# A change to a kernel

A Trainium2 kernel in raw Bass. Each change is traced through the code before it is run; then its result is given, and at the end why.

## The inputs

The reference program's inputs, by name, type and shape:

~~~text
L0_attn_x: float32 [4, 1024, 128]
L0_attn_Wqkv: float32 [128, 384]
L0_attn_Wo: float32 [128, 128]
L0_attn_conv_w: float32 [128, 7]
L0_ffn_gate_W: float32 [128, 8]
L0_ffn_W1: float32 [8, 128, 64]
L0_ffn_b1: float32 [8, 64]
L0_ffn_W2: float32 [8, 64, 128]
L0_ffn_b2: float32 [8, 128]
L0_ffn_Ws1: float32 [128, 64]
L0_ffn_bs1: float32 [64]
L0_ffn_Ws2: float32 [64, 128]
L0_ffn_bs2: float32 [128]
L0_ffn_route_scale: float32 []
~~~

## The kernel

This version passes the check below. Parts that the changes do not touch are left out, as marked.

~~~python
from contextlib import ExitStack
import numpy as np
import concourse.bass as bass
from concourse import mybir
F32 = mybir.dt.float32
BF16 = mybir.dt.bfloat16
ALU = mybir.AluOpType
ACT = mybir.ActivationFunctionType
AX_X = mybir.AxisListType.X
P = 128
HEADS = 8
HD = P // HEADS
TAPS = 7
EXPERTS = 8
HID = 64
T = 1024
NT = T // P
HALF = 512
TPH = HALF // P
EPS = 1e-5
BIG = 3.0e38
PRE = 512
VPRE = 64
LOW = -1
TERMS = [128, 512, 256, 0, 1, 2, 4, 8, 16, 32, 64, LOW]
NM = len(TERMS)
M_LOW = TERMS.index(LOW)
M_128 = TERMS.index(128)
M_TILES = TERMS.index(512)
M_SHIFT = TERMS.index(1)
SHIFTS = TERMS[M_SHIFT:M_LOW]
# ... lines 32 to 38 stand in the diff
CH = 5
N_DMA = 16
SHIFT_ROWS = 112
N_SHIFT_DMA = 16 * sum(3 if P - off > SHIFT_ROWS else 2 for off in SHIFTS)
N_PSA_FULL, N_PSA_FREE = 16, 14
PSA_V_TOK, PSA_FK_TOK, PSA_SCORES, PSA_SCORES_T, PSA_X, PSA_K, PSA_Q, PSA_V = range(8)
PSA_AHEAD = 2 * 4
N_PRODUCTS = (4, 8, 11)
# ... lines 47 to 53 stand in the diff
N_GATE_STEPS = 24
LAST_BANKS = (0, 1, 2, 3, 0, 1, 2, 0)
LAST_GATE_STEPS = (12, 15, 18, 21)
def upto(b, per_batch, n):
    return b * per_batch + n
def filled(b, use, half):
    return upto(b, N_PSA_FULL, PSA_AHEAD + 2 * use + half + 1)
def psF_bank(u, use):
    return upto(u, N_FRONT + N_HIDDEN, use) % 2
def freed(b, use, half):
    return upto(b, N_PSA_FREE, PSA_AHEAD + 2 * (use - (use > PSA_SCORES_T)) + half + 1)
class Chain:
    def __init__(self, sem, per_batch):
        self.sem, self.per_batch = sem, per_batch
    def start(self, eng, b):
        self.eng, self.b, self.n = eng, b, 0
    def __call__(self, ins):
        self.n += 1
        ins.then_inc(self.sem, 1)
        self.eng.wait_ge(self.sem, upto(self.b, self.per_batch, self.n))
    def done(self):
        assert self.n == self.per_batch, (self.n, self.per_batch)
def block_kernel(nc, x, Wqkv, Wo, conv_w, gate_W, W1, b1, W2, b2, Ws1, bs1, Ws2, bs2, route_scale, out):
    B = x.shape[0]
    x_tok = x.rearrange("b (j p) c -> b p j c", p=P)
    out_tok = out.rearrange("b (j p) c -> b p j c", p=P)
    with ExitStack() as ctx:
# ... lines 81 to 84 left out
        def sem(name):
            return ctx.enter_context(nc.semaphore(name))
        ctx.enter_context(nc.allow_non_contiguous_dma(reason="small bias vectors"))
        ident = sb("ident", [P, P])
# ... lines 89 to 97 left out
        neg_half = sb("neg_half", [P, NT])
        wqkv = sb("wqkv", [P, 3 * P])
        wo = sb("wo", [P, P])
        cw = sb("cw", [P, TAPS])
# ... lines 102 to 107 left out
        x_in = sb("x_in", [P, NT, P])
        x_res = sb("x_res", [P, NT, P])
        xn = sb("xn", [P, NT, P])
        x2 = sb("x2", [P, NT, P])
        xn3 = sb("xn3", [P, NT, P])
        fk_tok = sb("fk_tok", [P, NT, P])
# ... lines 114 to 117 left out
        var1, rstd1, nmr1 = sb("var1", [P, NT]), sb("rstd1", [P, NT]), sb("nmr1", [P, NT])
# ... lines 119 to 128 left out
        xnT = [sb(f"xnT{i}", [P, T]) for i in range(2)]
        kT = sb("kT", [P, PRE + T])
        vT = sb("vT", [P, VPRE + T])
        qT = sb("qT", [P, T])
# ... lines 133 to 136 left out
        prods = sb("prods", [P, 2 * QUADS, T])
        convT = [sb(f"convT{i}", [P, T]) for i in range(2)]
        tapT = [sb(f"tapT{i}", [P, T]) for i in range(3)]
# ... lines 140 to 146 left out
        x3T = sb("x3T", [P, T])
        gate_shared = sb("gate_shared", [P, T])
# ... lines 149 to 153 left out
        hid = sb("hid", [P, CH, T])
        y_out = sb("y_out", [P, NT, P])
        psA = psum("psA", [P, 2, HALF])
        psG = psum("psG", [P, 2, HALF])
        psH = psum("psH", [P, HALF])
        psY = psum("psY", [P, HALF])
        psF = psum("psF", [P, 2, HALF])
        wqkv_ld, conv_ld, wo_ld, ffn_ld = sem("wqkv_ld"), sem("conv_ld"), sem("wo_ld"), sem("ffn_ld")
        x_in_ld, x_res_ld, out_stored = sem("x_in_ld"), sem("x_res_ld"), [sem(f"out_stored{h}") for h in range(2)]
        pool_set, zeros_set, consts_ready = sem("pool_set"), sem("zeros_set"), sem("consts_ready")
        ident_ready = sem("ident_ready")
        w_zeroed, w_means, w_centred = sem("w_zeroed"), sem("w_means"), sem("w_centred")
        stats1 = sem("stats1")
        bn_done = sem("bn_done")
        first_step, first_var = sem("first_step"), sem("first_var")
        first_rstd, first_normed = sem("first_rstd"), sem("first_normed")
        ln1_ready, ln2_ready, ln3_ready, ln4_ready = sem("ln1_ready"), sem("ln2_ready"), sem("ln3_ready"), sem("ln4_ready")
        ln1_step, ln2_step, ln3_step, ln4_step = sem("ln1_step"), sem("ln2_step"), sem("ln3_step"), sem("ln4_step")
        xn_ready = sem("xn_ready")
        psA_full, psA_free, scores_read = sem("psA_full"), sem("psA_free"), sem("scores_read")
        k_feat, q_feat = sem("k_feat"), sem("q_feat")
        fk_ready, fq_ready = sem("fk_ready"), sem("fq_ready")
        kv_summed, kv_ready = sem("kv_summed"), sem("kv_ready")
        prod_ready, group_summed = sem("prod_ready"), sem("group_summed")
        logit_ready, prob_ready, softmax_step = sem("logit_ready"), sem("prob_ready"), sem("softmax_step")
# ... lines 179 to 185 stand in the diff
        hidden_full, hidden_free = sem("hidden_full"), sem("hidden_free")
        gates_turned, shared_ready = sem("gates_turned"), sem("shared_ready")
        gate_spread, gated = sem("gate_spread"), sem("gated")
        gate_step, gT_ready, experts_summed = sem("gate_step"), sem("gT_ready"), sem("experts_summed")
        ss4_ready, out_scaled = sem("ss4_ready"), sem("out_scaled")
# ... lines 191 to 206 stand in the diff
            if u < 2 * B - 1:
                return psF[:, psF_bank(u, use), :]
            return psY[:] if use == C4 else psH[:]
# ... lines 210 to 221 left out
        def output_tile(u, n):
            return (psH if u == 2 * B - 1 and n >= TPH // 2 else outputs(u))[:, bass.ts(n, P)]
        def end_parts(u):
            return [range(0, TPH // 2), range(TPH // 2, TPH)] if u == 2 * B - 1 else [range(TPH)]
        def turned_gates(u):
            return (psG[0:24, 1, :] if u < 2 * B - 1 else psH[0:24, :]).bitcast(BF16)[:, 0:HALF]
# ... lines 228 to 234 stand in the diff
            sp.dma_start(x_res[:], x_tok[0]).then_inc(x_res_ld, 16)
            sp.wait_ge(w_zeroed, 2)
            sp.dma_start(w1[:, 0:EXPERTS * HID].rearrange("d (e h) -> d e h", e=EXPERTS),
                         W1.rearrange("e d h -> d e h")).then_inc(ffn_ld, 16)
            sp.dma_start(w1[:, 4 * P:4 * P + EXPERTS], gate_W).then_inc(ffn_ld, 16)
            sp.dma_start(w1[:, 4 * P + HID:5 * P], Ws1).then_inc(ffn_ld, 16)
            sp.dma_start(w2[:, 0:4, :], W2.rearrange("(c e) h n -> (e h) c n", e=2)).then_inc(ffn_ld, 16)
            for part in range(3):
                sp.dma_start(w2[8 * part:8 * part + 8, 4, :], b2).then_inc(ffn_ld, 16)
            sp.dma_start(w2[24:25, 4, :], bs2.rearrange("(a n) -> a n", a=1)).then_inc(ffn_ld, 16)
            sp.dma_start(w2[HID:P, 4, :], Ws2).then_inc(ffn_ld, 16)
            sp.dma_start(b1c[:], b1.rearrange("(c e) h -> (e h) c", e=2)).then_inc(ffn_ld, 16)
# ... lines 247 to 253 stand in the diff
                sp.dma_start(x_res[:], x_tok[b]).then_inc(x_res_ld, 16)
            def shift_v(b):
                sp.wait_ge(psA_free, freed(b, PSA_V_TOK, 1))
                for n, off in enumerate(SHIFTS):
                    rows = min(SHIFT_ROWS, P - off)
                    sp.dma_start(v_shift[off:off + rows, n], v_tok[0:rows]).then_inc(v_shifted, 16)
                    if off + rows < P:
                        sp.dma_start(v_shift[off + rows:P, n], v_tok[rows:P - off]).then_inc(v_shifted, 16)
                    sp.dma_start(v_shift[0:off, n, 1:NT], v_tok[P - off:P, 0:NT - 1]).then_inc(v_shifted, 16)
            def store(u):
                for part in end_parts(u):
                    sp.wait_ge(out_ready[u % 2], upto(u // 2, TPH, part[-1] + 1))
                    tiles = slice(u % 2 * TPH + part[0], u % 2 * TPH + part[-1] + 1)
                    sp.dma_start(out_tok[u // 2][:, tiles], y_out[:, tiles]).then_inc(out_stored[u % 2], 16)
# ... lines 268 to 283 left out
        def _(pool):
# ... lines 285 to 294 left out
            def constants():
# ... lines 296 to 309 left out
                nc.gpsimd.memset(vT[:, 0:VPRE], 0.0).then_inc(consts_ready, 1)
            def more_constants():
                for m, off in enumerate(TERMS):
# ... lines 313 to 315 left out
                    else:
                        nc.gpsimd.affine_select(out=v, in_=v, compare_op=ALU.is_ge, fill=-BIG, base=-off,
                                                pattern=[[P, NT], [0, HEADS]], channel_multiplier=1)
                for n, off in enumerate(SHIFTS):
# ... lines 320 to 325 stand in the diff
                                            pattern=[[-2, 4], [-1, 2], [0, HID]],
                                            channel_multiplier=1).then_inc(pool_set, 1)
                    pool.wait_ge(pool_set, 4 + part)
                nc.gpsimd.memset(neg_half[0:1, 0:1], -0.5).then_inc(consts_ready, 1)
            def rstd_of(var, src, scale, rstd, step, value, cols):
                nc.gpsimd.tensor_scalar(var[:, cols], src, scale, EPS, ALU.mult, ALU.add).then_inc(step, 1)
                pool.wait_ge(step, value)
                return nc.gpsimd.tensor_tensor(rstd[:, cols], var[:, cols], neg_half[:, cols], ALU.pow)
            def first_rstds():
                for half in range(2):
                    cols = slice(half * TPH, (half + 1) * TPH)
# ... lines 337 to 366 left out
            def ln2(u):
                pool.wait_ge(ss2_ready, u + 1)
                cols = slice(u % 2 * TPH, (u % 2 + 1) * TPH)
                rstd_of(var2, ss2[:, cols], 1.0 / P, rstd2, ln2_step, u + 1, cols).then_inc(ln2_ready, 1)
            def ln3(u):
                pool.wait_ge(ss3_ready, u + 1)
                cols = slice(u % 2 * TPH, (u % 2 + 1) * TPH)
                rstd_of(var3, ss3[:, cols], 1.0 / P, rstd3, ln3_step, upto(u, 2, 1), cols).then_inc(ln3_step, 1)
                pool.wait_ge(ln3_step, upto(u, 2, 2))
                nc.gpsimd.tensor_tensor(nmr3[:, cols], neg_mean[:, u // 2 % 3, cols], rstd3[:, cols],
                                        ALU.mult).then_inc(ln3_ready, 1)
            def ln4(u):
                if u == 2 * B - 1:
                    pool.wait_ge(out_ready[1], upto(B - 1, TPH, 0))
                for i, part in enumerate(end_parts(u)):
                    pool.wait_ge(ss4_ready, u + 1 + i)
                    cols = slice(u % 2 * TPH + part[0], u % 2 * TPH + part[-1] + 1)
                    rstd_of(var4, ss4[:, cols], 1.0 / P, rstd4, ln4_step, u + 1 + i, cols).then_inc(ln4_ready, 1)
            def add_residual(u):
                tiles = slice(0, TPH)
                pool.wait_ge(out_scaled, u // 2 + 1)
                nc.gpsimd.tensor_tensor(y_out[:, tiles, :], y_out[:, tiles, :], x2[:, tiles, :],
                                        ALU.add).then_inc(out_ready[0], TPH)
# ... lines 390 to 395 stand in the diff
                if ffn:
                    ln2(u1)
                if 2 <= b < B:
                    ln4(u0 - 1)
                if attn and b:
# ... lines 401 to 403 left out
                if ffn and attn:
                    ln3(u1)
                if attn and b:
                    sum_taps_third(b)
# ... lines 408 to 413 stand in the diff
                    sum_taps_first(b + 1)
                if attn:
                    ln3(2 * b)
                if not attn:
# ... lines 418 to 422 left out
        def _(act):
            def copy(dst, src):
                return nc.scalar.activation(dst, src, ACT.Copy)
            def evacuate(b, use, half, dst):
# ... lines 427 to 440 stand in the diff
                for half in range(2):
                    evacuate(b - 1, PSA_X, half, xnT[b % 2][:, bass.ts(half, HALF)])
            def evacuate_k(b):
                for half in range(2):
                    evacuate(b - 1, PSA_K, half, kT[:, PRE + half * HALF:PRE + (half + 1) * HALF])
            def evacuate_q(b):
                for half in range(2):
                    evacuate(b - 1, PSA_Q, half, qT[:, bass.ts(half, HALF)])
            def evacuate_v(b):
                for half in range(2):
                    evacuate(b - 1, PSA_V, half, vT[:, VPRE + half * HALF:VPRE + (half + 1) * HALF])
            def scale_taps(b, taps):
                for tap in taps:
# ... lines 454 to 461 stand in the diff
                        act.wait_ge(fk_ready, upto(b, 1, 1))
                    elif tap == 5:
                        act.wait_ge(fq_ready, upto(b, 1, 1))
                    elif tap == 6:
# ... lines 466 to 477 stand in the diff
            def token_major_v(b):
                act.wait_ge(terms_ready, upto(b, NT, 0))
                for half in range(2):
# ... lines 481 to 487 stand in the diff
            def exponentials(b):
                act.wait_ge(logit_ready, upto(b, 1, 1))
                nc.scalar.activation(prob[:], prob[:], ACT.Exp, scale=float(HD) ** -0.5).then_inc(prob_ready, 1)
# ... lines 491 to 494 left out
            def norm2(u):
                act.wait_ge(y_ready, u + 1)
                for n, j in enumerate(unit_tiles(u)):
                    last = nc.scalar.activation(squares[:, j, :], attended(u % 2)[:, bass.ts(n, P)], ACT.Square,
                                                accum_out=ss2[:, j:j + 1])
                last.then_inc(ss2_ready, 1)
            def norm3_squares(u):
                for n, j in enumerate(unit_tiles(u)):
                    act.wait_ge(x2_ready, upto(u, TPH, n + 1))
                    last = nc.scalar.activation(squares[:, j, :], x2_of(u)[:, j, :], ACT.Square,
                                                bias=neg_mean[:, u // 2 % 3, j:j + 1], accum_out=ss3[:, j:j + 1])
                last.then_inc(ss3_ready, 1)
            def normalise3(u):
                act.wait_ge(ln3_ready, u + 1)
                for j in unit_tiles(u):
                    last = nc.scalar.activation(xn3[:, j, :], x2_of(u)[:, j, :], ACT.Identity, bias=nmr3[:, j:j + 1],
                                                scale=rstd3[:, j:j + 1])
# ... lines 512 to 523 left out
            def hidden(u, chunks):
                if u == 0:
                    act.wait_ge(ffn_ld, N_FFN_LD)
                for c in chunks:
                    act.wait_ge(hidden_full, upto(u, N_HIDDEN, c + 1))
                    nc.scalar.activation(hid[:, c, half_cols(u)], hidden_bank(u, c), ACT.Gelu,
                                         bias=b1c[:, c:c + 1]).then_inc(hidden_free, 1)
            def shared_hidden(u):
                nc.scalar.activation(hid[HID:P, 4, half_cols(u)], gate_shared[HID:P, half_cols(u)], ACT.Gelu,
                                     bias=bs1c[HID:P, :]).then_inc(shared_ready, 1)
# ... lines 534 to 539 left out
            def norm4(u):
# ... lines 541 to 543 left out
                for i, part in enumerate(end_parts(u)):
                    act.wait_ge(experts_summed, u + 1 + i)
                    for n in part:
                        j = unit_tiles(u)[n]
                        last = nc.scalar.activation(kept[:, n, :], output_tile(u, n), ACT.Square,
                                                    accum_out=ss4[:, j:j + 1])
                    last.then_inc(ss4_ready, 1)
            def scale_outputs(u):
                if u >= 2:
                    act.wait_ge(out_stored[0], upto(u // 2, N_DMA, 0))
                act.wait_ge(ln4_ready, u + 1)
                for j in range(TPH):
# ... lines 556 to 575 stand in the diff
                        gate_logits(u0)
                    if b:
                        scale_taps(b, range(5, TAPS))
                    if ffn:
                        norm3_squares(u1)
                        hidden(u0, range(0, 2))
# ... lines 582 to 589 stand in the diff
                        shared_hidden(u0)
                        gates_expert_major(u0)
                        gate_rows(u0)
                        evacuate_x3(u1)
# ... lines 594 to 599 stand in the diff
                    if ffn:
                        hidden(u1, range(0, 2))
                    if ffn:
                        norm4(u0)
                    if more:
# ... lines 605 to 607 left out
                    if ffn:
                        hidden(u1, range(2, 4))
                        shared_hidden(u1)
# ... lines 611 to 617 stand in the diff
                        nc.scalar.activation(table_load[:], neg_half[:, 0:1], ACT.Exp)
                        norm2(2 * b + 1)
                        normalise3(2 * b)
                    if more:
                        evacuate_v(b + 1)
# ... lines 623 to 651 left out
        def _(dve):
            nc.vector.memset(w1[:, 4 * P:5 * P], 0.0).then_inc(w_zeroed, 1)
            nc.vector.memset(w2[:, 4, :], 0.0).then_inc(w_zeroed, 1)
            nc.vector.memset(hid[0:32, 4, :], 1.0)
# ... lines 656 to 664 stand in the diff
                        last = nc.vector.bn_stats(bn[:, j, :], x_in[:, j, :])
                    first_chain(last)
                    for j in tiles:
                        last = nc.vector.bn_aggr(mv[:, j, :], bn[:, j, :])
                    first_chain(last)
                    nc.vector.tensor_scalar(var1[:, cols], mv[:, cols, 1], EPS, None, ALU.add).then_inc(first_var, 1)
                for half in range(2):
                    cols = slice(half * TPH, (half + 1) * TPH)
                    dve.wait_ge(first_rstd, half + 1)
# ... lines 674 to 685 stand in the diff
                dve.wait_ge(bn_done, upto(b - 1, 1, 1))
                for j in range(NT):
                    last = nc.vector.bn_aggr(mv[:, j, :], bn[:, j, :])
                last.then_inc(stats1, 1)
            def centre_weights():
                dve.wait_ge(consts_ready, 1)
                nc.vector.tensor_copy(identb[:], ident[:])
                dve.wait_ge(wo_ld, 16)
                nc.vector.tensor_reduce(row_mean[:, 0:1], wo[:], AX_X, ALU.add)
                dve.wait_ge(ffn_ld, N_FFN_LD)
                nc.vector.tensor_reduce(row_mean[:, 1:1 + CH], w2[:], AX_X, ALU.add).then_inc(w_means, 1)
                dve.wait_ge(w_means, 1)
                nc.vector.tensor_scalar(row_mean[:], row_mean[:], 1.0 / P, None, ALU.mult).then_inc(w_means, 1)
                dve.wait_ge(w_means, 2)
                nc.vector.tensor_scalar(wo[:], wo[:], row_mean[:, 0:1], None, ALU.subtract)
                nc.vector.tensor_tensor(w2[:], w2[:], row_mean[:, 1:1 + CH].unsqueeze(2).to_broadcast([P, CH, P]),
                                        ALU.subtract).then_inc(w_centred, 1)
            def key_features(b):
                dve.wait_ge(k_feat, upto(b, 1, 1))
                nc.vector.scalar_tensor_tensor(out=fkT[:], in0=kexp[:], scalar=1.0, in1=fkT[:], op0=ALU.min,
                                               op1=ALU.add, accum_out=ksum[:]).then_inc(fk_ready, 1)
            def query_features(b):
                dve.wait_ge(q_feat, upto(b, 1, 1))
# ... lines 709 to 723 stand in the diff
                nc.vector.tensor_scalar(ksum_sel[:, 16:16 + HEADS], head_sel[:], ksum[:], None, ALU.mult)
                beside(0)
                dve.wait_ge(kv_summed, upto(b, 1, 1))
                nc.vector.tensor_tensor(kv[:], psY[:, 0:P], head_mask[:], ALU.mult).then_inc(kv_ready, 1)
                beside(1)
            def softmax_logits(b):
                dve.wait_ge(psA_full, filled(b, PSA_SCORES_T, 1))
# ... lines 731 to 753 left out
            def weigh_low(b):
                dve.wait_ge(low_ready, upto(b, 1, 1))
                for half, src in enumerate((psH, psY)):
                    tiles = slice(half * TPH, (half + 1) * TPH)
# ... lines 758 to 762 left out
            def weigh(b, j, beside):
# ... lines 764 to 768 left out
                def term(m0, m1, src):
                    w = prob[:, j, m0:m1, :].unsqueeze(3).to_broadcast([P, m1 - m0, HEADS, HD])
                    dst = terms[:, j % TERM_BUFS, m0:m1, :].rearrange("p m (h d) -> p m h d", d=HD)
# ... lines 772 to 778 left out
                    term(M_128, M_128 + 1, v_tok[:, j - 1:j, :])
# ... lines 780 to 801 stand in the diff
                b, half = u // 2, u % 2
                dve.wait_ge(x_res_ld, upto(b, N_DMA, 16))
# ... lines 804 to 806 left out
                for j in range(half * TPH, (half + 1) * TPH):
                    nc.vector.scalar_tensor_tensor(out=x2_of(u)[:, j, :], in0=attended(half)[:, bass.ts(j % TPH, P)],
                                                   scalar=rstd2[:, j:j + 1],
                                                   in1=x_res[:, j, :], op0=ALU.mult, op1=ALU.add).then_inc(x2_ready, 1)
                    beside(j % TPH)
            def gates(u, steps):
# ... lines 813 to 815 left out
                tt, ts, red = nc.vector.tensor_tensor, nc.vector.tensor_scalar, nc.vector.tensor_reduce
                rec, copy = nc.vector.reciprocal, nc.vector.tensor_copy
# ... lines 818 to 876 left out
            def gate_hidden(u, chunks):
                cols = bass.ts(u % 2, HALF)
# ... lines 879 to 884 left out
            def finish(u):
                if u >= 2:
                    dve.wait_ge(out_stored[u % 2], upto(u // 2, N_DMA, 0))
                for i, part in enumerate(end_parts(u)):
                    dve.wait_ge(ln4_ready, u + 1 + i)
                    for n in part:
                        j = u % 2 * TPH + n
                        nc.vector.scalar_tensor_tensor(out=y_out[:, j, :], in0=output_tile(u, n), scalar=rstd4[:, j:j + 1],
                                                       in1=x2_of(u)[:, j, :], op0=ALU.mult,
                                                       op1=ALU.add).then_inc(out_ready[u % 2], 1)
            first_norm()
            dve.wait_ge(consts_ready, 1)
            dve.wait_ge(zeros_set, 1)
            for b in range(B + 1):
                attn, ffn, more = b < B, b >= 1, b < B - 1
                u0, u1 = 2 * b - 2, 2 * b - 1
# ... lines 901 to 914 stand in the diff
                            gates(u, (first + n,))
                    return beside
                if attn and not more:
                    products(b, 2)
                if attn and b >= 2:
# ... lines 920 to 922 left out
                if more:
                    products(b, 2, gate_step_of(u0, 0))
# ... lines 925 to 938 stand in the diff
                    weigh_low(b)
# ... lines 940 to 966 left out
        def _(pe):
            def claim_psA(b, use, half):
# ... lines 969 to 986 stand in the diff
                for half in range(2):
                    claim_psA(b, use, half)
# ... lines 989 to 996 stand in the diff
                project(b - 1, PSA_Q, 0)
            def project_v(b):
                project(b - 1, PSA_V, 2)
            def token_major_v(b):
                turn(b, PSA_V_TOK, lambda j: vT[:, VPRE + j * P:VPRE + (j + 1) * P])
            def token_major_fk(b):
                pe.wait_ge(fk_ready, upto(b, 1, 1))
                turn(b, PSA_FK_TOK, lambda j: fkT[:, bass.ts(j, P)])
            def linear_state(b, first):
                if not first:
                    pe.wait_ge(x2_ready, upto(b, NT, -TPH))
                pe.wait_ge(psA_free, freed(b, PSA_FK_TOK, 1))
                for j in range(NT):
                    ins = pe.matmul(psY[:, 0:P], fk_tok[:, j, :], v_tok[:, j, :], start=(j == 0), stop=(j == NT - 1))
# ... lines 1011 to 1016 stand in the diff
                for half in range(2):
                    if s == 0:
                        claim_psA(b, PSA_SCORES, half)
                    cols = bass.ts(half, HALF)
                    for q in range(QUADS):
                        off = TERMS[SLOTS * q + s]
                        none = off == 512 and half == 0
                        if none:
                            continue
                        low = off == LOW
                        ins = pe.matmul(psA[32 * q:32 * q + 32, half, :], ksum_sel[:] if low else slot_sel[:, s, :],
                                        fqT[:, cols] if low else prods[:, QUADS * (s % 2) + q, cols],
                                        start=(s == 0), stop=(s == 2))
                    if s == 2:
                        ins.then_inc(psA_full, 1)
                if s < 2:
                    ins.then_inc(group_summed, 1)
            def turn_scores(b):
                turn(b, PSA_SCORES_T, lambda j: scoresT[:, bass.ts(j, P)])
            def low(b):
# ... lines 1037 to 1039 left out
                for j in range(NT):
                    dst = (psY if j // TPH else psH)[:, bass.ts(j % TPH, P)]
# ... lines 1042 to 1111 left out
            def gates_expert_major(u):
# ... lines 1113 to 1115 left out
                dst = turned_gates(u)
                for n in range(TPH):
                    ins = pe.transpose(dst[:, bass.ts(n, P)], gparts[:, n].rearrange("p a e -> p (a e)"), identb[:])
# ... lines 1119 to 1124 stand in the diff
                        pe.wait_ge(gT_ready, u + 1)
                    if c >= 2 or u == 2 * B - 1:
                        pe.wait_ge(gated, upto(u, 4, c - 1))
                    pe.matmul(psG[:, c % 2, :], gate_sel[:, c, :], gT[:, u % 2, :], start=True, stop=True).then_inc(gate_spread, 1)
            def experts_out(u, tiles=range(TPH)):
# ... lines 1130 to 1144 left out
            def keep_busy(n, bank=psH):
                for k in range(n):
                    pe.transpose(bank[:, bass.ts(k % TPH, P)], ident[:], ident[:])
            pe.wait_ge(ident_ready, 1)
# ... lines 1149 to 1176 stand in the diff
                    turn_scores(b)
                    if ffn:
# ... lines 1179 to 1192 left out
                    if more:
                        project_k(b + 1)
                    if ffn:
                        hidden(u1, range(0, 2))
                    if b == 0:
# ... lines 1198 to 1203 stand in the diff
                                hidden(u1, range(2, 4))
                            if j == 4:
# ... lines 1206 to 1270 left out
~~~

## The check

Each version is built for the chip and then run in the instruction-level simulator with its race detector on. The run must end, and the outputs must be finite and agree with the reference within bounds. A version can fail by a data race, a semaphore race, a deadlock, NaN or inf, wrong values, a read of memory that it has not written, or a refusal by the build. The simulator fills memory that was never written with NaN and refuses most reads of bytes that still belong to an earlier tile.

## Change 1, to the kernel above

~~~diff
--- before.py
+++ after.py
@@ -32,7 +32,9 @@
 NV = M_LOW
 SLOTS, QUADS = 3, 4
 TERM_BUFS = 4
-WARM_UP = 28
+WARM_UP = 20
+FIRST_FILL_SUM, FIRST_FILL_TERMS = 20, 24
+POOL_PRODUCTS = ((0, 3), (1, 3), (2, 2))
 FILL_SUM = 12
 FILL_FRONT = 5
 FILL_X3, FILL_C4, FILL_LOGITS = 10, 4, 8
@@ -47,7 +49,6 @@
 N_SOFTMAX_STEPS = 5
 N_FIRST_STEPS = 4
 N_SUMS, N_SIDE = 4, 2
-N_CONV_STEPS = TAPS
 N_FRONT = 3
 N_HIDDEN = 4
 X3, C4, LOGITS = range(N_FRONT)
@@ -179,7 +180,8 @@
         v_shifted, low_ready, low_used = sem("v_shifted"), sem("low_ready"), sem("low_used")
         terms_ready, terms_summed = sem("terms_ready"), sem("terms_summed")
         tap_scaled, sums_added, side_added = sem("tap_scaled"), sem("sums_added"), sem("side_added")
-        conv_step = sem("conv_step")
+        first_ld, first_xn = [sem(f"first_ld{h}") for h in range(2)], [sem(f"first_xn{h}") for h in range(2)]
+        first_turned, first_products, first_taps, first_added = sem("first_turned"), sem("first_products"), sem("first_taps"), sem("first_added")
         hT_ready, y_ready = sem("hT_ready"), sem("y_ready")
         ss2_ready, x2_ready, ss3_ready, xn3_ready = sem("ss2_ready"), sem("x2_ready"), sem("ss3_ready"), sem("xn3_ready")
         front_full, front_free = sem("front_full"), sem("front_free")
@@ -191,16 +193,21 @@
         out_ready = [sem(f"out_ready{h}") for h in range(2)]
         softmax_chain = Chain(softmax_step, N_SOFTMAX_STEPS)
         first_chain = Chain(first_step, N_FIRST_STEPS)
-        conv_chain = Chain(conv_step, N_CONV_STEPS)
         def bank(tile):
             return tile // TPH, bass.ts(tile % TPH, P)
+        def first_bank(use, half):
+            return {PSA_K: psA, PSA_Q: psF, PSA_V: psG, PSA_FK_TOK: psF}[use][:, half, :]
+        def first_count(use, half):
+            return 7 + half if use == PSA_V else 3 + 2 * half + (use == PSA_Q)
+        def first_tap(tap):
+            return (convT[0][:], tapT[0][:], tapT[1][:], tapT[2][:], gate_shared[:], x3T[:], hid[:, 0, :])[tap]
         def tap_home(b, tap):
             return (convT[b % 2], tapT[0], tapT[1], tapT[2], kexp, qexp, tapT[0])[tap][:]
-        def product(eng, s, q):
+        def product(eng, s, q, t0=0, t1=T):
             off = TERMS[SLOTS * q + s]
-            t0 = HALF if off == 512 else 0
-            return eng.tensor_tensor(prods[:, QUADS * (s % 2) + q, t0:T], qT[:, t0:T],
-                                     kT[:, PRE - off + t0:PRE - off + T], ALU.mult)
+            t0 = max(t0, HALF if off == 512 else 0)
+            return eng.tensor_tensor(prods[:, QUADS * (s % 2) + q, t0:t1], qT[:, t0:t1],
+                                     kT[:, PRE - off + t0:PRE - off + t1], ALU.mult)
         def x2_of(u):
             return x2[:] if u < 2 * B - 2 else qexp[:].rearrange("p (j c) -> p j c", c=P)
         def front(u, use):
@@ -228,7 +235,9 @@
         block = ctx.enter_context(nc.Block())
         @block.sync
         def _(sp):
-            sp.dma_start(x_in[:], x_tok[0]).then_inc(x_in_ld, 16)
+            for half in range(2):
+                tiles = slice(half * TPH, (half + 1) * TPH)
+                sp.dma_start(x_in[:, tiles], x_tok[0][:, tiles]).then_inc(first_ld[half], 16)
             sp.dma_start(wqkv[:], Wqkv).then_inc(wqkv_ld, 16)
             sp.dma_start(cw[:], conv_w).then_inc(conv_ld, 16)
             sp.dma_start(wo[:], Wo).then_inc(wo_ld, 16)
@@ -247,7 +256,11 @@
             sp.dma_start(bs1c[HID:P, :], bs1.rearrange("(h a) -> h a", a=1)).then_inc(ffn_ld, 16)
             sp.dma_start(rscale[:], route_scale.rearrange("(a n) -> a n", a=1).to_broadcast([P, 1])).then_inc(ffn_ld, 16)
             def load_next(b):
-                sp.wait_ge(xn_ready, upto(b, NT, NT))
+                if b:
+                    sp.wait_ge(xn_ready, upto(b - 1, NT, NT))
+                else:
+                    sp.wait_ge(first_xn[0], 1)
+                    sp.wait_ge(first_xn[1], 1)
                 sp.dma_start(x_in[:], x_tok[b + 1]).then_inc(x_in_ld, 16)
             def load_residual(b):
                 sp.wait_ge(x2_ready, upto(b, NT, 0))
@@ -320,6 +333,22 @@
                     nc.gpsimd.memset(v_shift[0:off, n, 0, :], 0.0)
                 for e in range(EXPERTS):
                     nc.gpsimd.memset(first_pref[:, :, e:e + 1], float(EXPERTS - e))
+                nc.gpsimd.memset(neg_half[0:1, 0:1], -0.5).then_inc(consts_ready, 1)
+            def first_pool_products():
+                pool.wait_ge(psA_free, freed(-1, PSA_Q, 1))
+                for s, q in POOL_PRODUCTS:
+                    if s == 2:
+                        pool.wait_ge(group_summed, 1)
+                    product(nc.gpsimd, s, q).then_inc(first_products, 1)
+            def first_conv(half):
+                cols = bass.ts(half, HALF)
+                for tap in range(1, TAPS):
+                    pool.wait_ge(first_taps, tap + 1)
+                    if tap > 1:
+                        pool.wait_ge(first_added, (TAPS - 1) * half + tap - 1)
+                    nc.gpsimd.tensor_tensor(convT[0][:, cols], convT[0][:, cols], first_tap(tap)[:, cols],
+                                            ALU.add).then_inc(first_added, 1)
+            def gate_constants():
                 for part in range(3):
                     v = gate_sel[:].rearrange("r c (a n) -> r c a n", a=2)
                     nc.gpsimd.affine_select(out=v, in_=v, compare_op=ALU.not_equal, fill=1.0, base=-EXPERTS * part,
@@ -390,6 +419,8 @@
             first_rstds()
             constants()
             more_constants()
+            first_pool_products()
+            gate_constants()
             for b in range(B + 1):
                 attn, ffn, more = b < B, b >= 1, b < B - 1
                 u0, u1 = 2 * b - 2, 2 * b - 1
@@ -408,6 +439,9 @@
                 if ffn and attn:
                     ln4(u0)
                     add_residual(u0)
+                if b == 0:
+                    first_conv(0)
+                    first_conv(1)
                 if attn:
                     ln2(2 * b)
                 if more:
@@ -427,14 +461,34 @@
                 act.wait_ge(psA_full, filled(b, use, half))
                 copy(dst, psA[:, half, :]).then_inc(psA_free, 1)
             def normalise1(b, tiles=range(NT)):
-                if b:
-                    act.wait_ge(ln1_ready, upto(b - 1, 1, 1))
-                    act.wait_ge(psA_free, freed(b - 2, PSA_X, 1))
+                act.wait_ge(ln1_ready, upto(b - 1, 1, 1))
+                act.wait_ge(psA_free, freed(b - 2, PSA_X, 1))
                 for j in tiles:
-                    if b == 0 and j % TPH == 0:
-                        act.wait_ge(first_normed, j // TPH + 1)
                     nc.scalar.activation(xn[:, j, :], x_in[:, j, :], ACT.Identity, bias=nmr1[:, j:j + 1],
                                          scale=rstd1[:, j:j + 1]).then_inc(xn_ready, 1)
+            def first_normalise():
+                act.wait_ge(first_normed, 1)
+                for j in range(TPH):
+                    last = nc.scalar.activation(xn[:, j, :], x_in[:, j, :], ACT.Identity, bias=nmr1[:, j:j + 1],
+                                                scale=rstd1[:, j:j + 1])
+                last.then_inc(first_xn[0], 1)
+            def first_evacuate(use, half, dst):
+                act.wait_ge(psA_full, first_count(use, half))
+                copy(dst, first_bank(use, half)).then_inc(psA_free, 3 if (use, half) == (PSA_K, 0) else 1)
+            def first_evacuations():
+                for half in range(2):
+                    first_evacuate(PSA_K, half, kT[:, PRE + half * HALF:PRE + (half + 1) * HALF])
+                    first_evacuate(PSA_Q, half, qT[:, bass.ts(half, HALF)])
+                for half in range(2):
+                    first_evacuate(PSA_V, half, vT[:, VPRE + half * HALF:VPRE + (half + 1) * HALF])
+            def scale_first_taps(taps):
+                for tap in taps:
+                    if tap == 0:
+                        act.wait_ge(psA_free, freed(-1, PSA_V, 1))
+                        act.wait_ge(conv_ld, 16)
+                        act.wait_ge(consts_ready, 1)
+                    nc.scalar.activation(first_tap(tap), vT[:, VPRE - tap:VPRE - tap + T], ACT.Copy,
+                                         scale=cw[:, TAPS - 1 - tap:TAPS - tap]).then_inc(first_taps, 1)
             def evacuate_x(b):
                 if b >= 2:
                     act.wait_ge(y_ready, upto(b - 1, 2, 0))
@@ -454,8 +508,7 @@
                     if tap == 0:
                         act.wait_ge(psA_free, freed(b - 1, PSA_V, 1))
                         if b == 1:
-                            act.wait_ge(conv_ld, 16)
-                            act.wait_ge(consts_ready, 1)
+                            act.wait_ge(first_added, 2 * (TAPS - 1))
                         else:
                             act.wait_ge(hT_ready, upto(b - 1, 2, 0))
                     elif tap == 4:
@@ -466,12 +519,13 @@
                         act.wait_ge(sums_added, N_DMA * upto(b - 1, N_SUMS, 1))
                     nc.scalar.activation(tap_home(b, tap), vT[:, VPRE - tap:VPRE - tap + T], ACT.Copy,
                                          scale=cw[:, TAPS - 1 - tap:TAPS - tap]).then_inc(tap_scaled, 1)
-            def features(b):
+            def key_parts(b):
                 act.wait_ge(psA_free, freed(b - 1, PSA_Q, 1))
                 if b >= 2:
                     act.wait_ge(sums_added, N_DMA * upto(b - 1, N_SUMS, 0))
                 nc.scalar.activation(kexp[:], kT[:, PRE:PRE + T], ACT.Exp)
                 nc.scalar.activation(fkT[:], kT[:, PRE:PRE + T], ACT.Relu).then_inc(k_feat, 1)
+            def query_parts(b):
                 nc.scalar.activation(qexp[:], qT[:], ACT.Exp)
                 act.wait_ge(low_used, b)
                 nc.scalar.activation(fqT[:], qT[:], ACT.Relu).then_inc(q_feat, 1)
@@ -481,7 +535,9 @@
                     evacuate(b, PSA_V_TOK, half, v_tok[:, half * TPH:(half + 1) * TPH, :].rearrange("p j c -> p (j c)"))
             def token_major_fk(b):
                 for half in range(2):
-                    evacuate(b, PSA_FK_TOK, half, fk_tok[:, half * TPH:(half + 1) * TPH, :].rearrange("p j c -> p (j c)"))
+                    act.wait_ge(psA_full, filled(b, PSA_FK_TOK, half))
+                    copy(fk_tok[:, half * TPH:(half + 1) * TPH, :].rearrange("p j c -> p (j c)"),
+                         psA[:, half, :] if b else first_bank(PSA_FK_TOK, half)).then_inc(psA_free, 1)
             def scores(b):
                 for half in range(2):
                     evacuate(b, PSA_SCORES, half, scoresT[:, bass.ts(half, HALF)])
@@ -556,20 +612,17 @@
                     last = nc.scalar.activation(y_out[:, j, :], outputs(u)[:, bass.ts(j, P)], ACT.Copy,
                                                 scale=rstd4[:, j:j + 1])
                 last.then_inc(out_scaled, 1)
-            normalise1(0)
-            act.wait_ge(psA_free, freed(-1, PSA_X, 1))
-            evacuate_k(0)
-            evacuate_q(0)
-            features(0)
-            evacuate_v(0)
+            first_normalise()
+            first_evacuations()
+            key_parts(0)
+            token_major_v(0)
+            query_parts(0)
+            token_major_fk(0)
+            scale_first_taps(range(0, 4))
             for b in range(B + 1):
                 attn, ffn, more = b < B, b >= 1, b < B - 1
                 u0, u1 = 2 * b - 2, 2 * b - 1
                 if attn:
-                    if b == 0:
-                        token_major_v(b)
-                    if b == 0:
-                        token_major_fk(b)
                     if ffn:
                         evacuate_x3(u0)
                     if ffn:
@@ -582,8 +635,10 @@
                     if more and b:
                         normalise1(b + 1, range(0, TPH))
                     scores(b)
-                    if more:
-                        normalise1(b + 1, range(TPH if b else 0, NT))
+                    if b == 0:
+                        scale_first_taps(range(4, TAPS))
+                    if more and b:
+                        normalise1(b + 1, range(TPH, NT))
                     if ffn:
                         normalise3(u1)
                         hidden(u0, range(2, 4))
@@ -594,6 +649,8 @@
                     exponentials(b)
                     if ffn:
                         gate_logits(u1)
+                    if b == 0:
+                        normalise1(b + 1)
                     if more:
                         evacuate_x(b + 1)
                         evacuate_k(b + 1)
@@ -611,7 +668,8 @@
                         gates_expert_major(u1)
                         gate_rows(u1)
                     if more:
-                        features(b + 1)
+                        key_parts(b + 1)
+                        query_parts(b + 1)
                     norm2(2 * b)
                     if not more:
                         norm3_squares(2 * b)
@@ -656,9 +714,9 @@
             nc.vector.memset(hid[32:HID, 4, :], 0.0)
             nc.vector.memset(ksum_sel[:], 0.0).then_inc(zeros_set, 1)
             def first_norm():
-                dve.wait_ge(x_in_ld, N_DMA)
                 first_chain.start(dve, 0)
                 for half in range(2):
+                    dve.wait_ge(first_ld[half], N_DMA)
                     tiles = range(half * TPH, (half + 1) * TPH)
                     cols = slice(half * TPH, (half + 1) * TPH)
                     for j in tiles:
@@ -674,12 +732,17 @@
                     nc.vector.scalar_tensor_tensor(out=nmr1[:, cols], in0=mv[:, cols, 0], scalar=-1.0,
                                                    in1=rstd1[:, cols], op0=ALU.mult,
                                                    op1=ALU.mult).then_inc(first_normed, 1)
+                dve.wait_ge(first_normed, 2)
+                for j in range(TPH, NT):
+                    last = nc.vector.tensor_scalar(xn[:, j, :], x_in[:, j, :], rstd1[:, j:j + 1], nmr1[:, j:j + 1],
+                                                   ALU.mult, ALU.add)
+                last.then_inc(first_xn[1], 1)
                 nc.vector.tensor_scalar(neg_mean[:, 0, :], mv[:, :, 0], -1.0, None, ALU.mult)
                 for half in range(2):
                     dve.wait_ge(psA_full, filled(-1, PSA_X, half))
-                    nc.vector.tensor_copy(xnT[0][:, bass.ts(half, HALF)], psA[:, half, :]).then_inc(psA_free, 1)
+                    nc.vector.tensor_copy(xnT[0][:, bass.ts(half, HALF)], psA[:, half, :]).then_inc(first_turned, 1)
             def stats(b):
-                dve.wait_ge(x_in_ld, upto(b, N_DMA, N_DMA))
+                dve.wait_ge(x_in_ld, upto(b, N_DMA, 0))
                 for j in range(NT):
                     last = nc.vector.bn_stats(bn[:, j, :], x_in[:, j, :])
                 last.then_inc(bn_done, 1)
@@ -709,15 +772,21 @@
                 nc.vector.scalar_tensor_tensor(out=fqT[:], in0=qexp[:], scalar=1.0, in1=fqT[:], op0=ALU.min,
                                                op1=ALU.add).then_inc(fq_ready, 1)
             def products(b, s, beside=lambda n: None):
-                if s == 0:
+                if s == 0 and b:
                     dve.wait_ge(psA_free, freed(b - 1, PSA_Q, 1))
                 if s == 1:
                     dve.wait_ge(y_ready, upto(b, 2, 0))
                 if s == 2:
                     dve.wait_ge(group_summed, upto(b, 2, 1))
-                mine = [q for q in range(QUADS) if TERMS[SLOTS * q + s] != LOW]
+                mine = [q for q in range(QUADS) if TERMS[SLOTS * q + s] != LOW and (b or (s, q) not in POOL_PRODUCTS)]
+                if b == 0 and s == 0:
+                    dve.wait_ge(psA_free, first_count(PSA_Q, 0))
+                    for q in mine:
+                        product(nc.vector, s, q, 0, HALF)
+                    dve.wait_ge(psA_free, first_count(PSA_Q, 1))
                 for n, q in enumerate(mine):
-                    product(nc.vector, s, q).then_inc(prod_ready, 1)
+                    ins = product(nc.vector, s, q, HALF if b == 0 and s == 0 else 0, T)
+                    ins.then_inc(prod_ready, 2 if b == 0 and q == mine[-1] else 1)
                     beside(n)
             def linear_state(b, beside):
                 dve.wait_ge(fk_ready, upto(b, 1, 1))
@@ -780,22 +849,12 @@
                 beside(1)
                 term(M_SHIFT, M_LOW, v_shift[:, :, j, :]).then_inc(terms_ready, 1)
                 beside(2)
-            def first_conv(shifts):
-                if 0 in shifts:
-                    dve.wait_ge(psA_free, freed(-1, PSA_V, 1))
-                    dve.wait_ge(conv_ld, N_DMA)
-                    conv_chain.start(dve, 0)
-                for shift in shifts:
-                    v, w = vT[:, VPRE - shift:VPRE - shift + T], cw[:, TAPS - 1 - shift:TAPS - shift]
-                    if shift == 0:
-                        conv_chain(nc.vector.tensor_scalar(convT[0][:], v, w, None, ALU.mult))
-                    else:
-                        conv_chain(nc.vector.scalar_tensor_tensor(out=convT[0][:], in0=v, scalar=w, in1=convT[0][:],
-                                                                  op0=ALU.mult, op1=ALU.add))
             def add_conv(b, half):
                 dve.wait_ge(terms_summed, upto(b, NT, TPH * (half + 1)))
                 if b:
                     dve.wait_ge(sums_added, N_DMA * upto(b - 1, N_SUMS, N_SUMS))
+                else:
+                    dve.wait_ge(first_added, (TAPS - 1) * (half + 1))
                 cols = bass.ts(half, HALF)
                 nc.vector.tensor_tensor(hT[:, cols], psH[:], convT[b % 2][:, cols], ALU.add).then_inc(hT_ready, 1)
             def residual(u, beside=lambda n: None):
@@ -901,14 +960,13 @@
                 if attn:
                     products(b, 0)
                     if b == 0:
+                        products(b, 1)
                         key_features(0)
                     query_features(b)
-                    if more:
+                    if more and b:
                         stats(b + 1)
-                if b == 0:
-                    centre_weights()
-                if attn:
-                    products(b, 1)
+                    if b:
+                        products(b, 1)
                 def gate_step_of(u, first):
                     def beside(n):
                         if attn and ffn:
@@ -925,14 +983,12 @@
                 if attn:
                     linear_state(b, gate_step_of(u0, 3 if more else 0))
                     if b == 0:
+                        stats(b + 1)
+                        centre_weights()
                         dve.wait_ge(consts_ready, 2)
                     if ffn:
                         gates(u0, range(5 if more else 2, 24))
-                    if b == 0:
-                        first_conv(range(0, 4))
                     softmax_logits(b)
-                    if b == 0:
-                        first_conv(range(4, TAPS))
                     if ffn:
                         gate_hidden(u0, range(0, 4))
                     softmax_weights(b)
@@ -969,18 +1025,24 @@
                 if use == PSA_X:
                     if b >= 0:
                         pe.wait_ge(scores_read, upto(b, 2, half + 1))
+                elif use == PSA_SCORES and b == 0:
+                    pe.wait_ge(psA_free, freed(b, PSA_V_TOK, half))
                 elif use == PSA_V_TOK:
                     pe.wait_ge(psA_free, freed(b - 1, PSA_V, half))
                 else:
                     pe.wait_ge(psA_free, freed(b, use - 1, half))
-            def turn(b, use, src, later_half=None):
+            def turn(b, use, src):
                 for j in range(NT):
                     h, cols = bank(j)
-                    if j == TPH and later_half:
-                        pe.wait_ge(*later_half)
-                    if j % TPH == 0:
-                        claim_psA(b, use, h)
-                    ins = pe.transpose(psA[:, h, cols], src(j), ident[:])
+                    if j % TPH == 0 and use == PSA_X and b < 0:
+                        pe.wait_ge(first_xn[h], 1)
+                    if b == 0 and use == PSA_FK_TOK:
+                        dst = first_bank(use, h)
+                    else:
+                        dst = psA[:, h, :]
+                        if j % TPH == 0:
+                            claim_psA(b, use, h)
+                    ins = pe.transpose(dst[:, cols], src(j), ident[:])
                     if j % TPH == TPH - 1:
                         ins.then_inc(psA_full, 1)
             def project(b, use, part):
@@ -989,8 +1051,20 @@
                     pe.matmul(psA[:, half, :], wqkv[:, bass.ts(part, P)], xnT[(b + 1) % 2][:, bass.ts(half, HALF)],
                               start=True, stop=True).then_inc(psA_full, 1)
             def turn_x(b):
-                pe.wait_ge(xn_ready, upto(b, NT, TPH if b == 0 else NT))
-                turn(b - 1, PSA_X, lambda j: xn[:, j, :], later_half=(xn_ready, NT) if b == 0 else None)
+                if b:
+                    pe.wait_ge(xn_ready, upto(b - 1, NT, NT))
+                turn(b - 1, PSA_X, lambda j: xn[:, j, :])
+            def first_projection(use, part, half):
+                ins = pe.matmul(first_bank(use, half), wqkv[:, bass.ts(part, P)], xnT[0][:, bass.ts(half, HALF)],
+                                start=True, stop=True)
+                ins.then_inc(psA_full, 1)
+            def first_projections():
+                for half in range(2):
+                    pe.wait_ge(first_turned, half + 1)
+                    first_projection(PSA_K, 1, half)
+                    first_projection(PSA_Q, 0, half)
+                for half in range(2):
+                    first_projection(PSA_V, 2, half)
             def project_k(b):
                 project(b - 1, PSA_K, 1)
             def project_q(b):
@@ -1011,6 +1085,8 @@
                 ins.then_inc(kv_summed, 1)
             def sum_heads(b, s):
                 pe.wait_ge(prod_ready, upto(b, N_PRODUCTS[2], N_PRODUCTS[s]))
+                if b == 0:
+                    pe.wait_ge(first_products, s + 1)
                 if s == 2:
                     pe.wait_ge(fq_ready, upto(b, 1, 1))
                     pe.wait_ge(kv_ready, upto(b, 1, 1))
@@ -1119,6 +1195,8 @@
                 ins.then_inc(gates_turned, 1)
             def spread_gates(u, chunks):
                 for c in chunks:
+                    if c == 0 and u == 0:
+                        pe.wait_ge(consts_ready, 3)
                     if c == 0 and u % 2 == 0 and 0 < u < 2 * B - 2:
                         pe.wait_ge(out_ready[1], upto(u // 2, TPH, 0))
                     if c < 2:
@@ -1149,28 +1227,29 @@
             keep_busy(WARM_UP, psG[:, 0, :])
             pe.wait_ge(wqkv_ld, 16)
             turn_x(0)
-            project_k(0)
-            project_q(0)
-            project_v(0)
+            first_projections()
             for b in range(B + 1):
                 attn, ffn, more = b < B, b >= 1, b < B - 1
                 u0, u1 = 2 * b - 2, 2 * b - 1
                 if attn:
                     if b == 0:
                         token_major_v(b)
-                        token_major_fk(b)
                         pe.wait_ge(consts_ready, 1)
                     sum_heads(b, 0)
+                    if b == 0:
+                        token_major_fk(b)
+                        sum_heads(b, 1)
                     if ffn:
                         turn_x3(u0)
                         gate_logits(u0)
                     linear_state(b, b == 0)
                     if ffn:
                         turn_logits(u0)
-                    sum_heads(b, 1)
+                    if b:
+                        sum_heads(b, 1)
                     if ffn:
                         hidden(u0, range(0, 2))
-                    keep_busy(FILL_SUM, psG[:, 1, :])
+                    keep_busy(FILL_SUM if b else FIRST_FILL_SUM, psG[:, 1, :])
                     sum_heads(b, 2)
                     if ffn:
                         hidden(u0, (2,))
@@ -1198,6 +1277,8 @@
                         project_q(b + 1)
                     if ffn:
                         experts_out(u0)
+                    if b == 0:
+                        keep_busy(FIRST_FILL_TERMS, psG[:, 1, :])
                     for j in range(NT):
                         if ffn:
                             if j == 2:
~~~

### Trace

1. Hunks in order.
- Constants: WARM_UP 20, fill counts, POOL_PRODUCTS; N_CONV_STEPS goes.
- Semaphores: conv_step is replaced by first_ld, first_xn, first_turned, first_products, first_taps, first_added.
- Helpers: first_bank (psA, psF, psG), first_count, first_tap; product gains t0, t1.
- SP: x_in loads in halves; load_next waits differently.
- Pool: first_pool_products, first_conv, gate_constants; consts_ready now has three increments.
- ACT: first_normalise, first_evacuate, scale_first_taps; features is split; normalise1(1) moves after exponentials(0).
- DVE: xn half 1, first_turned, split products, stats(1) and centre_weights moved, first_conv removed.
- PE: claim_psA, turn, first_projections, sum_heads, spread_gates, loop order, fills.

2. Do the psA_full numbers still fit? The X turns give 1, 2. first_projections issues K0, Q0, K1, Q1, V0, V1, giving 3 to 8. first_count gives K0=3, Q0=4, K1=5, Q1=6, V=7, 8. V_TOK gives 9, 10 and FK_TOK 11, 12; sum_heads s=2 gives 13, 14. filled(0, PSA_SCORES, 0) = 8+4+1 = 13. These agree.

3. psA_free lost two DVE increments. `3 if (use, half) == (PSA_K, 0) else 1` restores them: K0 makes 3, Q0 4, K1 5, Q1 6, V0 7, V1 8, all from ACT in order. freed(-1, PSA_Q, 1) = 6 and freed(-1, PSA_V, 1) = 8. V_TOK then makes 9, 10 and FK 11, 12; linear_state waits for 12 and SCORES_T for 13 and 14.

4. Prologue banks. K0 overwrites psA bank 0, holding the X turn; `pe.wait_ge(first_turned, half + 1)` puts it after the DVE copy. Q goes to psF and V to psG, where only PE warm-up writes came before. V_TOK claims 7 and 8, so K's reads and V's writes to vT are complete. FK_TOK writes psF without a claim: the earlier claim of 8 on the same PE stream covers the Q evacuations. No two engines share one of these banks at once.

5. Can sum_heads(0, 0) open its psA group before FK is turned? FK uses psF at b=0, and `elif use == PSA_SCORES and b == 0` waits for 9 and 10, after v_tok is copied. The four q occupy distinct quadrants, so the start flags, whose region the Trainium skill's PSUM page gives as bank by quadrant, do not clear one another. Nothing else enters psA until s=2 ends; keep_busy goes to psG bank 1.

6. Products. s=0: DVE does q=0,1,2 (offsets 128, 0, 4), Pool q=3 (32). The first halves need kT and qT columns below 512, covered by psA_free 4; the second halves follow 6. prod_ready gets 1, 1, 2 = 4. s=1: offsets 512, 1, 8 on DVE, 64 on Pool; the total is 8. s=2: 256 and 2 add 1 and 2, giving 11. This matches N_PRODUCTS. Pool's (2,2) overwrites prods slot 2 only after group_summed 1; PE waits `first_products, s + 1`. The operands are all SBUF, legal for GpSimd.

7. Could evacuate_k(1) overwrite kT under Pool's last read? ACT reaches it after exponentials(0), which needs logits, turned scores and sum_heads s=2, hence first_products 3. It cannot.

8. First normalisation. The DVE half reads nmr1 only after `dve.wait_ge(first_normed, 2)`; rstd1 came after first_rstd 2. load_next(0) waits for both first_xn semaphores; the second also covers DVE's bn_stats, since VectorE is FIFO by the skill's PSUM page. x_in_ld now reaches 16 with the second batch, and stats(1) waits upto(1,16,0)=16. xn_ready reaches 8 with normalise1(1); turn_x(1) and load_next(1) ask for 8. normalise1(1) waits psA_free 2, which is weak, but ACT already waited psA_full 8, after every X transpose.

9. Convolution. ACT writes seven taps: convT[0], tapT0 to 2, gate_shared, x3T, hid chunk 0. The source vT is covered by psA_free 8, the padding by consts_ready 1, and cw by conv_ld 16. Pool half 0: tap 1 waits first_taps 2; tap 2 waits first_added 1; tap 6 waits 5 and makes 6. Half 1 tap 1 touches new columns; tap 2 waits 7; the end is 12. add_conv waits 6 and then 12. For reuse, scale_taps(1) tap 0 waits 12 before tapT0 to 2 are rewritten. Would x3T or hid be overwritten early at u=0? They need x2 of unit 0, which depends on ln2(0), issued by Pool after first_conv(1) and its own in-order work; add_conv half 1 also gates batch 0's second half. The declarations and other aliases of left-out buffers are not visible.

10. Cycles at b=0. DVE does both product groups, key, query, products 2, linear_state, stats(1), centring, then logits. PE does V_TOK, sum 0, FK, sum 1, linear, sum 2. FK needs key_features, which needs only k_feat. ACT's token_major_fk needs PE past sum 0, which needs v_tok, already copied by ACT, and Pool's first product. Pool's third product needs group_summed 1 only.

11. stats(1) sits after linear_state(0), and its wait on bn_done is inside the same function, so it meets its own increment. ACT's normalise1(1) comes after exponentials(0), so logits do not depend on it. Pool's first_conv needs taps 4 to 6, issued after scores(0). The ln1 call is in left-out lines; it had to precede ln2(0) in the passing order, and first_conv waiting on either side of it closes no loop.

12. consts_ready: DVE still waits for 2 before softmax, and PE waits for 3 before the first gate_sel use. The second memset of neg_half could race with an ACT read; the printed read is under `not more`, long after ln2(0), which Pool issues after it. The pool_set numbering in gate_constants is unchanged.

13. Removed names: conv_chain and features have no remaining printed use. centre_weights is later but still before batch 0's softmax, and its consumers wait on w_centred in left-out lines.

14. Weighing: no printed line yields a fault. The riskiest new access is Pool reading taps from x3T, gate_shared and hid while ACT reuses scratch; `act.wait_ge(first_added, 2 * (TAPS - 1))` and add_conv's wait close it. The remaining doubt lies in left-out aliases. The forecast is a pass.

Verdict before the run: it passes the check (chance of passing: 82 in 100).

### Result

The version failed with a data race.

~~~text
RaceCondition: Single-core race (core 0)
READ(kT) without proper synchronization with prior op WRITE(kT) which is Pool instruction #23, but this READ is only synchronized with Pool instructions through #19.
Prior Instruction I-206 :  PL Memset out=[dt.float32@kT_set:[[1536, 128], [1, 512]]] mode=Const constant=0 
Current Instruction I-259 :  PL TensorTensor wait:S[psA_free]>=6 out=[dt.float32@prods_set+3072:[[8192, 128], [1, 1024]]] in=[dt.float32@qT_set:[[1024, 128], [1, 1024]], dt.float32@kT_set+480:[[1536, 128], [1, 1024]]] op=AluOpType.mult  update:S[first_products]++1
~~~

## Trying a fix

The message sets a Pool product's read of kT against Pool's own Memset, instruction #23. Its input starts at column 480: PRE is 512 and the first pair in POOL_PRODUCTS, (0, 3), has offset 32, so columns 480 to 511 are zero padding. The only wait before it is `psA_free >= 6`, which covers ACT's kT and qT copies. The read is synchronized with Pool only through #19; program order does not supply #20 to #23. The change set this off by adding `first_pool_products` without a padding wait. DVE's products had `dve.wait_ge(consts_ready, 1)`.

The repair can wait for a Pool increment issued after the memset. Count 2, on the memset ending `more_constants`, covers #23 and all of that set-up. One wait at the top serves all three Pool products, whose offsets 32, 64 and 16 all reach the padding. `first_conv` reads no padding, only scaled taps.

~~~diff
--- before.py
+++ after.py
@@ -336,4 +336,5 @@
                 nc.gpsimd.memset(neg_half[0:1, 0:1], -0.5).then_inc(consts_ready, 1)
             def first_pool_products():
+                pool.wait_ge(consts_ready, 2)
                 pool.wait_ge(psA_free, freed(-1, PSA_Q, 1))
                 for s, q in POOL_PRODUCTS:
~~~

Both consts_ready increments precede the wait in Pool's own queue and depend on nothing after it, so it adds no cycle. The third increment comes later, in `gate_constants`, so the counts stay 1, 2, 3. All three padding reads become ordered after the memset. What remains is a second fault hidden by the first: the repeated neg_half write against a left-out ACT read, or an alias of the scratch taps. That keeps the chance moderate. Chance of passing: 68 in 100.

The patched version passed the check.

The run confirms that a Pool wait on `consts_ready` 2 orders the pad memset before all three Pool products; the patched version was not run on a chip. It cures the reported race and keeps the change whole. Whether count 1 would do was not run. "The only wait before it" is too strong: `first_rstds`, whose body is mostly left out, holds a Pool wait on `first_var` that comes earlier; inside `first_pool_products` the `psA_free` wait was the only one before the first product. The forecast's `neg_half` and alias faults, guessed at left-out lines, did not show.

## Why change 1 failed

The deciding rule is the checker's: a Pool read of bytes that an earlier Pool instruction wrote needs a wait on completion or an explicit drain. Before the change, the wait on `consts_ready` ahead of DVE's batch loop protected these reads.

On a chip the Trainium skill's GPSIMD page limits the hazard to partitions that a different core wrote. Each core finishes its share of one instruction before starting the next. Both instructions span 128 partitions, so each core reads only what it wrote itself. By that page only the checker objects here, and the page and the message differ on this same-core case. Not run on a chip.

The trace in hindsight. Step 6 went wrong. It closed the Pool products with "The operands are all SBUF, legal for GpSimd" and treated kT's readiness as a matter of K columns "covered by psA_free 4". It never worked out the shifted start `PRE - off + t0`, which is 480, 448 and 496 for Pool's three pairs, all inside the pad.

The printed code showed the gap: `first_pool_products()` follows `more_constants()` and waits only for `psA_free` before its first product, and adds only `group_summed` before its third. The printed `vT[:, 0:VPRE]` memset hints at the like pad for kT, whose memset itself stands in left-out lines.

Step 9 did ask for `consts_ready` 1 for vT's padding; step 6 did not ask it for kT. Step 14 repeated the miss: its "no printed line yields a fault" is false, and the new Pool access that failed was the kT pad, not the taps. The semaphore totals of steps 2, 3, 5 and 6 hold, and the patched version leaves them as they were.

To carry over. When an operation moves to another engine, compute its full operand range, pads included, and check that every writer is ordered before the new read, by a wait or an explicit drain on the new queue or by a chain of waits that leads to it. For this checker, that includes a memset earlier on the same Pool queue.
